# A change to a kernel

A Trainium2 kernel in Tile for eight cores. Each change is traced through the code before it is run; then its result is given, and at the end why.

## The inputs

From the reference program:

~~~python
kernel_name = 'mk_adj_resnorm_d4_adj_r2_1aa055'
~~~

The reference program's inputs, by name, type and shape, before any split over the cores:

~~~text
x: bfloat16 [8, 1024, 128]
adj: bfloat16 [8, 1024, 1024]
nodemask: bfloat16 [8, 1024]
L0_gnn_Wq: bfloat16 [128, 128]
L0_gnn_Wk: bfloat16 [128, 128]
L0_gnn_Wv: bfloat16 [128, 128]
L0_gnn_Wo: bfloat16 [128, 128]
L0_gnn_bo: bfloat16 [128]
L1_gnn_W_w: bfloat16 [128, 128]
L1_gnn_W_b: bfloat16 [128]
L1_gnn_a_w: bfloat16 [256]
L1_gnn_a_b: bfloat16 [1]
L2_gnn_W: bfloat16 [128, 128]
L2_gnn_bW: bfloat16 [128]
L2_gnn_wai: bfloat16 [1, 128]
L2_gnn_bai: bfloat16 [1]
L2_gnn_waj: bfloat16 [1, 128]
L2_gnn_baj: bfloat16 [1]
L3_gnn_W: bfloat16 [128, 128]
L3_gnn_b: bfloat16 [128]
~~~

## The kernel

This version passes the check below. Lines that stand in the diff are not repeated here, as marked.

~~~python
import contextlib
import concourse.bass as bass
from concourse import mybir
from concourse.libnrt import PhysicalAddress, get_dma_mask_from_physical, logical_to_physical_core_id
from concourse.masks import make_identity
BF = mybir.dt.bfloat16
F32 = mybir.dt.float32
ACT = mybir.ActivationFunctionType
OP = mybir.AluOpType
PSUM = bass.MemoryType.PSUM
EPS = 1e-5
def input_shard_spec():
    ax = ("core_a", "core_b", "hbm")
    return {
        "x": (ax, None, None),
        "adj": (ax, None, None),
        "nodemask": (ax, None),
    }
def kernel(tc, ins, outs):
    nc = tc.nc
    out = outs[0]
    NB = 8
    pe, dve, act, pool = nc.tensor, nc.vector, nc.scalar, nc.gpsimd
    QBS = [(0, 1), (1, 1), (2, 2), (4, 2), (6, 2)]
    with contextlib.ExitStack() as es:
        cst = es.enter_context(tc.tile_pool(name="cst", bufs=1))
        big = es.enter_context(tc.tile_pool(name="big", bufs=1))
        wk = es.enter_context(tc.tile_pool(name="wk", bufs=2))
        sm = es.enter_context(tc.tile_pool(name="sm", bufs=4))
        ep = es.enter_context(tc.tile_pool(name="ep", bufs=9))
# ... lines 31 to 43 stand in the diff
            return v.rearrange("p (a b) -> p a b", b=shape[2]) if len(shape) == 3 else v
# ... lines 45 to 50 stand in the diff
        wnames = ["L0_gnn_Wq", "L0_gnn_Wk", "L0_gnn_Wv", "L0_gnn_Wo", "L1_gnn_W_w", "L2_gnn_W", "L3_gnn_W"]
        act.dma_start(wn[1][:], ins[wnames[1]][:, :])
        act.dma_start(wn[0][:], ins[wnames[0]][:, :])
        act.preload_act_table_set("natural_log_exp_and_others")
        ident = cst.tile([128, 128], BF, name="ident")
        make_identity(nc, ident[:])
        cen = cst.tile([128, 128], BF, name="cen")
        pool.tensor_scalar(cen[:], ident[:], 1.0 / 128.0, None, op0=OP.subtract)
        av = ins["adj"][0, :, :].rearrange("(p b) j -> p b j", b=NB)
        an = [None] * NB
        for b0, nb in [(0, 1)]:
            t = big.tile([128, nb, 1024], BF, name=f"an{b0}")
            nc.sync.dma_start(t[:], av[:, b0:b0 + nb, :])
            for i in range(nb):
                an[b0 + i] = t[:, i, :]
        nc.sync.dma_start(wn[2][:], ins[wnames[2]][:, :])
        for b0, nb in [(1, 2), (3, 2), (5, 3)]:
            t = big.tile([128, nb, 1024], BF, name=f"an{b0}")
            nc.sync.dma_start(t[:], av[:, b0:b0 + nb, :])
            for i in range(nb):
                an[b0 + i] = t[:, i, :]
        for i in range(3, 7):
            nc.sync.dma_start(wn[i][:], ins[wnames[i]][:, :])
        cols = cst.tile([128, 8], BF, name="cols")
        nc.sync.dma_start(cols[:, 0:1], ins["L1_gnn_a_w"][128:256].unsqueeze(1))
        nc.sync.dma_start(cols[:, 1:2], ins["L2_gnn_wai"][0, :].unsqueeze(1))
        nc.sync.dma_start(cols[:, 2:3], ins["L2_gnn_waj"][0, :].unsqueeze(1))
        nc.sync.dma_start(cols[:, 3:4], ins["L2_gnn_bW"][:].unsqueeze(1))
        nc.sync.dma_start(cols[:, 4:5], ins["L2_gnn_bai"][:].partition_broadcast(128))
        nc.sync.dma_start(cols[:, 5:6], ins["L2_gnn_baj"][:].partition_broadcast(128))
        rows = cst.tile([1, 4, 128], BF, name="rows")
        for i, n in enumerate(["L0_gnn_bo", "L1_gnn_W_b", "L2_gnn_bW", "L3_gnn_b"]):
            nc.sync.dma_start(rows[:, i, :], ins[n][:].unsqueeze(0))
        pid = nc.sync.partition_id()
        nmask = cst.tile([128, NB], BF, name="nmask")
        nc.sync.dma_start(nmask[:], ins["nodemask"][0, :].rearrange("(p b) -> p b", b=NB))
        ones1 = cst.tile([1, 128], BF, name="ones1")
        dve.memset(ones1[:], 1.0)
        epst = cst.tile([128, 2], F32, name="epst")
        dve.memset(epst[:, 0:1], EPS)
        dve.memset(epst[:, 1:2], 1.0 + 1e-8)
        hmb = cst.tile([128, 8, 256], BF, name="hmb")
        hm = cst.tile([128, 8], F32, name="hm")
        dve.memset(hm[:], 1.0)
# ... lines 95 to 102 stand in the diff
        kT = [big.tile([128, 512], BF, name=f"kT{i}") for i in range(2)]
        qmp = tc.alloc_tile_pool(name="qmp", bufs=1)
        qm = [qmp.tile([128, 8, 128 * nb], BF, name=f"qm{i}") for i, (b0, nb) in enumerate(QBS)]
        vp = [big.tile([128, 4, 8, 17], BF, name=f"vp{i}") for i in range(2)]
        AT = big.tile([128, NB, 1024], BF, name="AT")
        WT = big.tile([128, NB, 1024], BF, name="WT")
        MT = big.tile([128, NB, 1024], BF, name="MT")
        hs = big.tile([128, NB, 129], F32, name="hs")
        y1 = big.tile([128, NB, 128], BF, name="y1")
        x1b = big.tile([128, NB, 128], F32, name="x1b")
        g1 = big.tile([128, NB, 130], BF, name="g1")
        bias_bc = cst.tile([128, 2, 128], F32, name="bias_bc")
        wTa = big.tile([128, 4, 132], BF, name="wTa")
        rowc = cst.tile([1, 3, 132], BF, name="rowc")
        def tr(ps_ap, in_ap):
            pe.transpose(ps_ap, in_ap, ident[:])
        def xTb(b):
            return xT[b // 4][:, (b % 4) * 128:(b % 4 + 1) * 128]
        def kTb(b):
            return kT[b // 4][:, (b % 4) * 128:(b % 4 + 1) * 128]
        psS = tc.alloc_tile_pool(name="psS", bufs=3, space=PSUM)
# ... lines 124 to 130 stand in the diff
        for b in range(4):
            tr(px0[:, b, :], x_nat[:, b, :])
# ... lines 133 to 139 stand in the diff
        qs0 = wk.tile([128, 256], BF, name="qs0", tag="qs")
        dve.tensor_copy(qs0[:, 0:128], pq[:])
        act.copy(kT[0][:, 0:128], pk[:, 0:128])
        for h in range(2):
            dve.tensor_tensor(out=qm[0][:, 4 * h:4 * h + 4, :], in0=hmb[:, 4 * h:4 * h + 4, 0:128], in1=qs0[:, 0:128].unsqueeze(1).to_broadcast([128, 4, 128]), op=OP.mult)
        pe.matmul(pk[:, 128:512], lhsT=wqk[:, 0, :], rhs=xT[0][:, 128:512], start=True, stop=True)
        act.copy(kT[0][:, 128:512], pk[:, 128:512])
        px1 = psS.tile([128, 4, 128], BF, name="px1", tag="s")
# ... lines 148 to 234 stand in the diff
            pool.tensor_tensor(out=cab[:, 1:2], in0=cols[:, 4:5], in1=cols[:, 5:6], op=OP.add)
# ... lines 236 to 281 stand in the diff
            for i in range(nb):
# ... lines 283 to 303 stand in the diff
                act.activation(ef[:, b0 + i:b0 + i + 1], src[i][:, 128:129], ACT.Exp, scale=rs1[:, b0 + i:b0 + i + 1])
            for i in range(nb):
# ... lines 306 to 320 stand in the diff
                for g in range(nb):
                    units.append((qi, b0, nb, kt, g))
        NU = len(units)
        sc, pt_, accs = {}, {}, {}
        def emit_qk(u):
            qi, b0, nb, kt, g = units[u]
            nh = 8 // nb
            s = psS.tile([128, nh, 128 * nb], F32, name="s", tag="s")
            for w in range(2):
                hh = nh // 2
                pe.matmul(s[:, hh * w:hh * (w + 1), :], lhsT=kTb(kt), rhs=qm[qi][:, g * nh + hh * w:g * nh + hh * (w + 1), :], start=True, stop=True)
            sc[u] = s
        def emit_exp(u):
            qi, b0, nb, kt, g = units[u]
            nh = 8 // nb
            e = ep.tile([128, nh, 128 * nb], BF, name="e", tag="e")
            act.activation(e[:], sc.pop(u)[:], ACT.Exp, scale=0.25)
            pt_[u] = e
        def emit_wt(u, eng):
            qi, b0, nb, kt, g = units[u]
            nh = 8 // nb
            e = pt_[u]
            p = pp.tile([128, nh, 128 * nb], BF, name="p", tag="p")
            eng.tensor_tensor(
                out=p[:], in0=e[:],
                in1=WT[:, kt, b0 * 128:(b0 + nb) * 128].unsqueeze(1).to_broadcast([128, nh, 128 * nb]), op=OP.mult)
            pt_[u] = p
        def emit_av(u):
            qi, b0, nb, kt, g = units[u]
            nh = 8 // nb
            if kt == 0 and g == 0:
                accs[qi] = psA.tile([128, 2, 8, 17], F32, name="acc", tag="acc")
            acc = accs[qi]
            p = pt_.pop(u)
            for hh in range(nh):
                for i in range(nb):
                    pe.matmul(
# ... lines 358 to 424 stand in the diff
        ini = cst.tile([1, 2, 130], BF, name="ini")
        dve.memset(ini[:], 0.0)
        dve.memset(ini[:, :, 128:129], 1e-30)
        def new_acc(name, init):
            t = [psL.tile([128, 2, 130], F32, name=f"{name}{g}", tag=f"pa{g}") for g in range(4)]
            for g in range(4):
                pe.matmul(t[g][:], lhsT=ones1[:], rhs=init, start=True, stop=False, skip_group_check=True)
            return t
        def agg(pa, c, w, lhs, rhs, stop):
            for b in range(8):
                pe.matmul(pa[b // 2][:, b % 2, 0:w], lhsT=lhs(c, b), rhs=rhs, start=False, stop=stop, skip_group_check=True)
        zin = cst.tile([1, 2, 130], BF, name="zin")
        dve.memset(zin[:], 0.0)
# ... lines 438 to 444 stand in the diff
        x2 = big.tile([128, NB, 128], BF, name="x2")
        y2 = big.tile([128, NB, 128], BF, name="y2")
        g2 = big.tile([128, NB, 130], BF, name="g2")
        dis = cst.tile([128, NB], F32, name="dis")
        G = big.tile([128, 1024], BF, name="G")
        Fp = cst.tile([128, NB], F32, name="Fp")
        H = cst.tile([128, NB], F32, name="H")
        rd1 = cst.tile([128, NB], F32, name="rd1")
        ss2 = cst.tile([128, NB], F32, name="ss2")
        rs2 = cst.tile([128, NB], F32, name="rs2")
        db = big.tile([128, NB, 128], F32, name="db")
        x2T = big.tile([128, NB, 128], BF, name="x2T")
        def square(src, acc_):
            junk = wk.tile([128, 128], BF, name="junk", tag="junk", bufs=4)
            act.activation(junk[:], src, ACT.Square, accum_out=acc_)
        for g in range(4):
            bs = slice(2 * g, 2 * g + 2)
            dve.reciprocal(rd1[:, bs], pa[g][:, :, 128])
            for b in (2 * g, 2 * g + 1):
                dve.scalar_tensor_tensor(out=y2[:, b, :], in0=pa[g][:, b % 2, 0:128], scalar=rd1[:, b:b + 1], in1=x1b[:, b, :], op0=OP.mult, op1=OP.add)
                square(y2[:, b, :], ss2[:, b:b + 1])
            act.activation(rs2[:, bs], ss2[:, bs], ACT.Ln, scale=1.0 / 128.0, bias=epst[:, 0:1])
            act.activation(rs2[:, bs], rs2[:, bs], ACT.Exp, scale=-0.5)
            for b in (2 * g, 2 * g + 1):
                dve.tensor_scalar(x2[:, b, :], y2[:, b, :], rs2[:, b:b + 1], None, op0=OP.mult)
            pt = psL.tile([128, 2, 128], BF, name="pt", tag=f"x{g % 2}")
            for i in range(2):
                tr(pt[:, i, :], x2[:, 2 * g + i, :])
            dve.tensor_copy(x2T[:, bs, :], pt[:])
            if g % 2:
                pg = psA.tile([128, 512], F32, name="pg", tag="acc")
                pe.matmul(pg[:], lhsT=va[:], rhs=x2T[:, 2 * g - 2:2 * g + 2, :], start=True, stop=True)
# ... lines 477 to 483 stand in the diff
                act.activation(H[:, b:b + 1], pz[:, 128:129], ACT.Exp, scale=0.8)
                if i == 0:
                    act.activation(g2[:, b, 0:128], pz[:, 0:128], ACT.Copy, scale=Fp[:, b:b + 1])
                else:
                    dve.tensor_scalar(g2[:, b, 0:128], pz[:, 0:128], Fp[:, b:b + 1], None, op0=OP.mult)
            pool.tensor_copy(g2[:, bs, 128], Fp[:, bs])
        nH = cst.tile([128, NB], F32, name="nH")
        g2h = big.tile([128, NB, 130], BF, name="g2h")
        RELU = {1: pool, 2: dve, 4: pool, 5: dve, 7: dve}
        for c in RELU:
            pool.tensor_scalar(nH[:, c:c + 1], H[:, c:c + 1], -1.0, None, op0=OP.mult)
        for c in RELU:
            pool.tensor_scalar(g2h[:, c, 0:129], g2[:, c, 0:129], H[:, c:c + 1], None, op0=OP.mult)
        pa2 = new_acc("pb", ini[:])
        for c in range(8):
            t2 = ep.tile([128, 1024], BF, name="t2", tag="e")
            if c in RELU:
                act.activation(t2[:], G[:], ACT.Relu, bias=nH[:, c:c + 1])
            else:
                dve.tensor_scalar(t2[:], G[:], H[:, c:c + 1], None, op0=OP.max)
            p2 = pp.tile([128, 1024], BF, name="p2", tag="p")
            RELU.get(c, dve).tensor_tensor(out=p2[:], in0=t2[:], in1=MT[:, c, :], op=OP.mult)
            if c in RELU:
                agg(pa2, c, 129, lambda c, b: MT[:, c, b * 128:(b + 1) * 128], g2h[:, c, 0:129], False)
            agg(pa2, c, 129, lambda c, b: p2[:, b * 128:(b + 1) * 128], g2[:, c, 0:129], c == 7)
        for g in range(4):
            bs = slice(2 * g, 2 * g + 2)
            act.activation(dis[:, bs], pa[g][:, :, 129], ACT.Ln, bias=epst[:, 1:2])
        act.activation(dis[:], dis[:], ACT.Exp, scale=-0.5)
        for b in range(NB):
            pool.tensor_scalar(db[:, b, :], bias_bc[:, 1, :], dis[:, b:b + 1], None, op0=OP.mult)
        x3 = big.tile([128, NB, 128], BF, name="x3")
        y3 = big.tile([128, NB, 128], BF, name="y3")
        g3 = big.tile([128, NB, 128], BF, name="g3")
        ss3 = cst.tile([128, NB], F32, name="ss3")
        rs3 = cst.tile([128, NB], F32, name="rs3")
        rd3 = cst.tile([128, NB], F32, name="rd3")
        dr3 = cst.tile([128, NB], F32, name="dr3")
        mdis = cst.tile([128, NB], F32, name="mdis")
        y3T = big.tile([128, NB, 128], BF, name="y3T")
        pool.tensor_tensor(out=mdis[:], in0=dis[:], in1=nmask[:], op=OP.mult)
        for g in range(4):
            bs = slice(2 * g, 2 * g + 2)
            dve.reciprocal(rd3[:, bs], pa2[g][:, :, 128])
            for b in (2 * g, 2 * g + 1):
                dve.scalar_tensor_tensor(out=y3[:, b, :], in0=pa2[g][:, b % 2, 0:128], scalar=rd3[:, b:b + 1], in1=x2[:, b, :], op0=OP.mult, op1=OP.add)
                square(y3[:, b, :], ss3[:, b:b + 1])
            pt = psL.tile([128, 2, 128], BF, name="pt", tag=f"x{g % 2}")
            for i in range(2):
                tr(pt[:, i, :], y3[:, 2 * g + i, :])
# ... lines 534 to 540 stand in the diff
            for b in (2 * g, 2 * g + 1):
                dve.scalar_tensor_tensor(out=g3[:, b, :], in0=pz[:, b % 2, :], scalar=dr3[:, b:b + 1], in1=db[:, b, :], op0=OP.mult, op1=OP.add)
                pool.tensor_scalar(x3[:, b, :], y3[:, b, :], rs3[:, b:b + 1], None, op0=OP.mult)
        x4 = [big.tile([128, 2, 128], BF, name=f"x4{g}") for g in range(4)]
        qmp.release()
        evp = es.enter_context(tc.tile_pool(name="evp", bufs=1))
        ev = [evp.tile([128, 7, 256], BF, name=f"ev{g}") for g in range(4)]
        ov = out[:, :, :].rearrange("r (p b) f -> p r (b f)", b=NB)
        y4 = big.tile([128, NB, 128], BF, name="y4")
        st4 = cst.tile([128, NB, 6], F32, name="st4")
        mv4 = cst.tile([128, NB, 2], F32, name="mv4")
        rs4 = cst.tile([128, NB], F32, name="rs4")
        with tc.collective(replica_groups=[list(range(8))], shared_outs=[e[:] for e in ev], sems=4) as cc:
            pa3 = new_acc("pc", zin[:])
            for c in range(8):
                agg(pa3, c, 128, ATb, g3[:, c, :], False)
                pe.matmul(pa3[c // 2][:, c % 2, 0:128], lhsT=ident[:], rhs=g3[:, c, :], start=False, stop=(c == 7), skip_group_check=True)
            for g in range(4):
                bs = slice(2 * g, 2 * g + 2)
                for b in (2 * g, 2 * g + 1):
                    rl = wk.tile([128, 128], BF, name="rl", tag="rl", bufs=4)
                    act.activation(rl[:], pa3[g][:, b % 2, 0:128], ACT.Relu, scale=mdis[:, b:b + 1])
                    dve.tensor_tensor(out=y4[:, b, :], in0=rl[:], in1=x3[:, b, :], op=OP.add)
                    dve.bn_stats(out=st4[:, b, :], in_=y4[:, b, :])
                    dve.bn_aggr(out=mv4[:, b, :], in_=st4[:, b, :])
                act.activation(rs4[:, bs], mv4[:, bs, 1], ACT.Ln, bias=epst[:, 0:1])
                act.activation(rs4[:, bs], rs4[:, bs], ACT.Exp, scale=-0.5)
                for b in (2 * g, 2 * g + 1):
                    dve.tensor_scalar(x4[g][:, b % 2, :], y4[:, b, :], mv4[:, b, 0:1], rs4[:, b:b + 1], op0=OP.subtract, op1=OP.mult)
                for arm in tc.SwitchCoreId([mybir.EngineType.Pool], n=128):
                    rank = arm.logical % 8
                    phys = [logical_to_physical_core_id(arm.logical - rank + q, arm.node_id_4, trn_type="TRN2") for q in range(8)]
                    masks = [get_dma_mask_from_physical(phys[q], phys[0]) for q in range(8)]
                    if rank:
                        pa_ = PhysicalAddress.from_phys(phys[0])
                        cc.remote_dma(ev[g][:, rank - 1, :], x4[g][:].rearrange("p b f -> p (b f)"), remote_sem=cc.sems[g],
                                      pid=pa_.pnc, routing_id=pa_.rid, dma_engine_mask=masks[rank])
                    else:
                        if g == 0:
                            cc.wait_entry_barrier(synchronizes=[])
                        cc.wait_inc(cc.sems[g], sum(bin(m).count("1") for m in masks[1:]), acquire=[ev[g][:]])
                with tc.If(pid == 0):
                    nc.sync.dma_start(ov[:, 0, g * 256:(g + 1) * 256], x4[g][:].rearrange("p b f -> p (b f)"))
                    nc.sync.dma_start(ov[:, 1:8, g * 256:(g + 1) * 256], ev[g][:])
~~~

## The check

Each version is built for the chip and then run in the instruction-level simulator with its race detector on. The run must end, and the outputs must be finite and agree with the reference within bounds. A version can fail by a data race, a semaphore race, a deadlock, NaN or inf, wrong values, a read of memory that it has not written, or a refusal by the build. The simulator fills memory that was never written with NaN and refuses most reads of bytes that still belong to an earlier tile. Tile gives a tile its slot at its first write; tiles of one tag take their slots in the order in which the code first writes them, while other ready work may be reordered; a deadlock over slots is found when the kernel is built. The race detector takes semaphore waits and drains, with what follows from them, as order. Queue order serves between TensorE's matmuls and transposes, except in the row-tile case below; on another engine it does not order a compute instruction's write after an earlier compute instruction's read, whatever the distance. It also counts as data races, when nothing orders them, two engines on one PSUM bank and 32-partition quadrant, reads included; two matmuls from different row tiles of one tiling mode into one bank and quadrant; and two Pool instructions in which different Q7 cores both read or both write the same 16 partitions, the cores being counted from each operand's start partition. A wait on an engine's compute instruction covers its earlier compute instructions. Most reads of SBUF or PSUM bytes last written under another tensor's name are refused, padding included.

## Change 1, to the kernel above

~~~diff
--- before.py
+++ after.py
@@ -31,13 +31,11 @@
         pp = es.enter_context(tc.tile_pool(name="pp", bufs=9))
         psM = es.enter_context(tc.tile_pool(name="psM", bufs=1, space=PSUM))
         mbank = psM.tile([128, 2, 256], F32, name="mbank", tag="m")
-        turn = [0]
-        def half(shape, dt):
-            turn[0] ^= 1
-            v = mbank[:, turn[0], :]
+        def half(lane, shape, dt):
             n = 1
             for d in shape[1:]:
                 n *= d
+            v = mbank[:, lane, :]
             if dt is not F32:
                 v = v.bitcast(dt)
             v = v[:, 0:n]
@@ -45,6 +43,8 @@
         psA = es.enter_context(tc.tile_pool(name="psA", bufs=1, space=PSUM))
         ms = contextlib.ExitStack()
         ms.enter_context(tc.manual_schedule())
+        wrm = cst.tile([128, 512], BF, name="wrm")
+        dve.memset(wrm[:], 0.0)
         x_nat = big.tile([128, NB, 128], BF, name="x_nat")
         nc.sync.dma_start(x_nat[:], ins["x"][0, :, :].rearrange("(p b) f -> p b f", b=NB))
         wn = [big.tile([128, 128], BF, name=f"wn{i}") for i in range(7)]
@@ -95,8 +95,6 @@
         pool.affine_select(out=hm[:], in_=hm[:], pattern=[[-16, 8]], compare_op=OP.is_ge, fill=0.0, base=0, channel_multiplier=1)
         pool.affine_select(out=hm[:], in_=hm[:], pattern=[[16, 8]], compare_op=OP.is_ge, fill=0.0, base=15, channel_multiplier=-1)
         dve.tensor_copy(hmb[:], hm[:].unsqueeze(2).to_broadcast([128, 8, 256]))
-        wrm = cst.tile([128, 512], BF, name="wrm")
-        dve.memset(wrm[:], 0.0)
         xT = [big.tile([128, 512], BF, name=f"xT{i}") for i in range(2)]
         wT = [big.tile([128, 132], BF, name=f"wT{i}") for i in range(7)]
         wqk = big.tile([128, 2, 128], BF, name="wqk")
@@ -124,7 +122,7 @@
         pwm = psS.tile([128, 512], F32, name="pwm", tag="s")
         for _ in range(7):
             pe.matmul(pwm[:], lhsT=wrm[:, 0:128], rhs=wrm[:], start=True, stop=True)
-        pw = half([128, 2, 128], BF)
+        pw = half(0, [128, 2, 128], BF)
         tr(pw[:, 0, :], wn[1][:])
         tr(pw[:, 1, :], wn[0][:])
         px0 = psA.tile([128, 4, 128], BF, name="px0", tag="acc")
@@ -133,7 +131,7 @@
         dve.tensor_copy(wqk[:], pw[:])
         dve.tensor_copy(xT[0][:, 0:128], px0[:, 0, :])
         act.copy(xT[0][:, 128:512], px0[:, 1:4, :].rearrange("p b f -> p (b f)"))
-        pq = half([128, 128], F32)
+        pq = half(1, [128, 128], F32)
         pe.matmul(pq[:], lhsT=wqk[:, 1, :], rhs=xTb(0), start=True, stop=True)
         pk = psS.tile([128, 512], F32, name="pk", tag="s")
         pe.matmul(pk[:, 0:128], lhsT=wqk[:, 0, :], rhs=xTb(0), start=True, stop=True)
@@ -148,87 +146,84 @@
         for b in range(4):
             tr(px1[:, b, :], x_nat[:, 4 + b, :])
         dve.tensor_copy(xT[1][:], px1[:].rearrange("p b f -> p (b f)"))
-        def at_block(b, eng=None):
+        def at_block(ln, b, eng=None):
             for hf in range(2):
-                pt = half([128, 4, 128], BF)
+                yield "P"
+                pt = half(ln, [128, 4, 128], BF)
                 for c in range(4):
                     tr(pt[:, c, :], an[b][:, 4 * hf + c:1024:8])
-                yield
+                yield "D"
                 dve.tensor_copy(AT[:, 4 * hf:4 * hf + 4, b * 128:(b + 1) * 128], pt[:])
                 if hf:
                     dve.tensor_scalar(WT[:, :, b * 128:(b + 1) * 128], AT[:, :, b * 128:(b + 1) * 128], 1e-6, None, op0=OP.add)
-                yield
             if eng is None:
-                yield
+                yield "D"
             (eng or dve).tensor_scalar(MT[:, :, b * 128:(b + 1) * 128], AT[:, :, b * 128:(b + 1) * 128], 0.0, None, op0=OP.is_gt)
-            if eng is None:
-                yield
-        def q_block(qi):
+        def q_block(ln, qi):
             b0, nb = QBS[qi]
-            pq = half([128, 256], F32)
+            yield "P"
+            pq = half(ln, [128, 256], F32)
             for i in range(nb):
                 pe.matmul(pq[:, i * 128:(i + 1) * 128], lhsT=wqk[:, 1, :], rhs=xTb(b0 + i), start=True, stop=True)
-            yield
+            yield "D"
             qs = wk.tile([128, 256], BF, name="qs", tag="qs")
             dve.tensor_copy(qs[:, 0:128 * nb], pq[:, 0:128 * nb])
-            yield
-            yield
+            yield "D"
             dve.tensor_tensor(out=qm[qi][:], in0=hmb[:, :, 0:128 * nb], in1=qs[:, 0:128 * nb].unsqueeze(1).to_broadcast([128, 8, 128 * nb]), op=OP.mult)
-            yield
-        def k_half1():
+        def k_half1(ln):
             for hf in range(2):
-                pk = half([128, 256], F32)
+                yield "P"
+                pk = half(ln, [128, 256], F32)
                 pe.matmul(pk[:], lhsT=wqk[:, 0, :], rhs=xT[1][:, hf * 256:(hf + 1) * 256], start=True, stop=True)
-                yield
+                yield "D"
                 dve.tensor_copy(kT[1][:, hf * 256:(hf + 1) * 256], pk[:])
-                yield
-        def v_quarter(q):
+        def v_quarter(ln, q):
             if q == 0:
+                yield "P"
                 pool.memset(vp[0][:, :, :, 16:17], 1.0)
                 pool.memset(vp[1][:, :, :, 16:17], 1.0)
-                pw = half([128, 128], BF)
+                pw = half(ln, [128, 128], BF)
                 tr(pw[:], wn[2][:])
-                yield
+                yield "D"
                 dve.tensor_copy(wT[2][:, 0:128], pw[:])
-                yield
             hf, o = q // 2, 2 * (q % 2)
-            pv = half([128, 2, 128], F32)
+            yield "P"
+            pv = half(ln, [128, 2, 128], F32)
             for b in range(2):
                 pe.matmul(pv[:, b, :], lhsT=xT[hf][:, (o + b) * 128:(o + b + 1) * 128], rhs=wT[2][:, 0:128], start=True, stop=True)
-            yield
+            yield "D"
             dve.tensor_copy(vp[hf][:, o:o + 2, :, 0:16], pv[:].rearrange("p b (h d) -> p b h d", d=16))
-            yield
         wai_bc = cst.tile([128, 128], BF, name="wai_bc")
         bw_bc = cst.tile([128, 128], BF, name="bw_bc")
         wsum = cst.tile([128, 1], BF, name="wsum")
         va = cst.tile([128, 128], BF, name="va")
         cab = cst.tile([128, 2], F32, name="cab")
-        def weights_a():
+        def weights(ln):
             for o in (0, 2):
-                pw2 = half([128, 2, 128], F32)
+                yield "P"
+                pw2 = half(ln, [128, 2, 128], F32)
                 for i in range(2):
                     pe.matmul(pw2[:, i, :], lhsT=wn[3 + o + i][:], rhs=(cen if o + i < 3 else ident)[:], start=True, stop=True)
-                yield
+                yield "D"
                 dve.tensor_copy(wTa[:, o:o + 2, 0:128], pw2[:])
-                if not o:
-                    yield
-            pool.tensor_copy(wai_bc[:], cols[:, 1:2].to_broadcast([128, 128]))
-            pool.tensor_copy(bw_bc[:], cols[:, 3:4].to_broadcast([128, 128]))
-            pool.tensor_tensor(out=wsum[:], in0=cols[:, 1:2], in1=cols[:, 2:3], op=OP.add)
+            yield "D"
+            dve.tensor_copy(wai_bc[:], cols[:, 1:2].to_broadcast([128, 128]))
+            dve.tensor_copy(bw_bc[:], cols[:, 3:4].to_broadcast([128, 128]))
+            dve.tensor_tensor(out=wsum[:], in0=cols[:, 1:2], in1=cols[:, 2:3], op=OP.add)
             rsum = cst.tile([1, 3], F32, name="rsum")
             dve.tensor_reduce(out=rsum[:], in_=rows[:, 0:3, :], axis=mybir.AxisListType.X, op=OP.add)
-            pool.tensor_scalar(rsum[:], rsum[:], 1.0 / 128.0, None, op0=OP.mult)
-            pool.memset(rowc[:], 0.0)
+            yield "D"
+            dve.tensor_scalar(rsum[:], rsum[:], 1.0 / 128.0, None, op0=OP.mult)
+            dve.memset(rowc[:], 0.0)
             for i in range(3):
-                pool.tensor_scalar(rowc[:, i, 0:128], rows[:, i, :], rsum[:, i:i + 1], None, op0=OP.subtract)
-            yield
-        def weights_b():
-            pr = half([128, 136], F32)
+                dve.tensor_scalar(rowc[:, i, 0:128], rows[:, i, :], rsum[:, i:i + 1], None, op0=OP.subtract)
+            yield "P"
+            pr = half(ln, [128, 136], F32)
             pe.matmul(pr[:, 132:133], lhsT=wn[4][:], rhs=cols[:, 0:1], start=True, stop=True)
             pe.matmul(pr[:, 133:134], lhsT=wn[5][:], rhs=cols[:, 2:3], start=True, stop=True)
             pe.matmul(pr[:, 0:128], lhsT=wn[5][:], rhs=wai_bc[:], start=True, stop=True)
             pe.matmul(pr[:, 128:129], lhsT=bw_bc[:], rhs=wsum[:], start=True, stop=True)
-            yield
+            yield "D"
             dve.tensor_copy(wTa[:, 1:3, 128], pr[:, 132:134])
             dve.tensor_copy(va[:], pr[:, 0:128])
             dve.tensor_copy(cab[:, 0:1], pr[:, 128:129])
@@ -236,46 +231,47 @@
             pool.tensor_tensor(out=cab[:, 1:2], in0=cab[:, 1:2], in1=cab[:, 0:1], op=OP.add)
             pool.tensor_scalar(cab[:, 1:2], cab[:, 1:2], -0.8, None, op0=OP.mult)
             pool.memset(g1[:, :, 129:130], 1.0)
-            yield
-            pb = half([128, 2, 128], F32)
+            yield "P"
+            pb = half(ln, [128, 2, 128], F32)
             pe.matmul(pb[:, 0, :], lhsT=ones1[:], rhs=rowc[:, 1, 0:128], start=True, stop=True)
             pe.matmul(pb[:, 1, :], lhsT=ones1[:], rhs=rows[:, 3, :], start=True, stop=True)
-            yield
+            yield "D"
             dve.tensor_copy(bias_bc[:], pb[:])
-            yield
         st1 = cst.tile([128, NB, 6], F32, name="st1")
         rs1 = cst.tile([128, NB], F32, name="rs1")
         ef = cst.tile([128, NB], F32, name="ef")
-        def post0(qi, acc):
+        def post0(ln, qi, acc):
             b0, nb = QBS[qi]
             bs = slice(b0, b0 + nb)
+            last = qi == len(QBS) - 1
+            yield "D"
             r = sm.tile([128, 2, 8], F32, name="r", tag="r")
             dve.reciprocal(r[:, 0:nb, :], acc[:, 0:nb, :, 16])
             at = wk.tile([128, 2, 8, 16], BF, name="at", tag="at")
             dve.tensor_tensor(
                 out=at[:, 0:nb].rearrange("p a h d -> p (a h) d"), in0=acc[:, 0:nb, :, 0:16].rearrange("p a h d -> p (a h) d"),
                 in1=r[:, 0:nb].rearrange("p a h -> p (a h)").unsqueeze(2).to_broadcast([128, nb * 8, 16]), op=OP.mult)
-            yield
-            yield
-            pt2 = half([128, 2, 128], BF)
+            yield "D"
+            yield "P"
+            pt2 = half(ln, [128, 2, 128], BF)
             for i in range(nb):
                 tr(pt2[:, i, :], at[:, i, :, :].rearrange("p h d -> p (h d)"))
-            yield
+            yield "D"
             atT = wk.tile([128, 2, 128], BF, name="atT", tag="atT")
             dve.tensor_copy(atT[:, 0:nb], pt2[:, 0:nb])
-            yield
-            po = half([128, 2, 128], F32)
+            yield "P"
+            po = half(ln, [128, 2, 128], F32)
             for i in range(nb):
                 pe.matmul(po[:, i, :], lhsT=xTb(b0 + i), rhs=cen[:], start=True, stop=False)
                 pe.matmul(po[:, i, :], lhsT=ones1[:], rhs=rowc[:, 0, 0:128], start=False, stop=False)
                 pe.matmul(po[:, i, :], lhsT=atT[:, i, :], rhs=wTa[:, 0, 0:128], start=False, stop=True)
-            yield
+            yield "D"
             dve.tensor_copy(y1[:, bs, :], po[:, 0:nb])
-            yield
-            pt3 = half([128, 2, 128], BF)
+            yield "P"
+            pt3 = half(ln, [128, 2, 128], BF)
             for i in range(nb):
                 tr(pt3[:, i, :], y1[:, b0 + i, :])
-            yield
+            yield "D"
             yT = wk.tile([128, 2, 128], BF, name="yT", tag="yT")
             dve.tensor_copy(yT[:, 0:nb], pt3[:, 0:nb])
             mv = sm.tile([128, 2, 2], F32, name="mv", tag="mv")
@@ -283,21 +279,24 @@
                 dve.bn_stats(out=st1[:, b0 + i, :], in_=y1[:, b0 + i, :])
             for i in range(nb):
                 dve.bn_aggr(out=mv[:, i, :], in_=st1[:, b0 + i, :])
-            yield
-            last = qi == len(QBS) - 1
             src = []
-            for i in range(nb):
-                ph = half([128, 129], F32)
-                pe.matmul(ph[:], lhsT=yT[:, i, :], rhs=wTa[:, 1, 0:129], start=True, stop=True)
-                src.append(ph[:])
-                if not last:
-                    yield
+            if last:
+                yield "P"
+                ph = psA.tile([128, 2, 129], F32, name="ph", tag="acc")
+                for i in range(nb):
+                    pe.matmul(ph[:, i, :], lhsT=yT[:, i, :], rhs=wTa[:, 1, 0:129], start=True, stop=True)
+                    src.append(ph[:, i, :])
+            else:
+                for i in range(nb):
+                    yield "P"
+                    ph = half(ln, [128, 129], F32)
+                    pe.matmul(ph[:], lhsT=yT[:, i, :], rhs=wTa[:, 1, 0:129], start=True, stop=True)
+                    yield "D"
                     dve.tensor_copy(hs[:, b0 + i, :], ph[:])
-                    src[i] = hs[:, b0 + i, :]
-                    yield
-            if not last:
-                yield
-                yield
+                    src.append(hs[:, b0 + i, :])
+                yield "A"
+                yield "A"
+            yield "A"
             act.activation(rs1[:, bs], mv[:, 0:nb, 1], ACT.Ln, bias=epst[:, 0:1])
             act.activation(rs1[:, bs], rs1[:, bs], ACT.Exp, scale=-0.5)
             for i in range(nb):
@@ -306,15 +305,17 @@
                 b = b0 + i
                 pool.tensor_scalar(x1b[:, b, :], y1[:, b, :], rs1[:, b:b + 1], None, op0=OP.mult)
                 pool.tensor_tensor(out=x1b[:, b, :], in0=x1b[:, b, :], in1=bias_bc[:, 0, :], op=OP.add)
-            yield
             if not last:
-                yield
-                yield
+                yield "A"
+                yield "A"
+            yield "D"
             for i in range(nb):
                 b = b0 + i
                 dve.tensor_scalar(g1[:, b, 0:128], src[i][:, 0:128], rs1[:, b:b + 1], ef[:, b:b + 1], op0=OP.mult, op1=OP.mult)
-            (pool if not last else act).__getattribute__("tensor_copy" if not last else "copy")(g1[:, bs, 128], ef[:, bs])
-            yield
+            if last:
+                act.copy(g1[:, bs, 128], ef[:, bs])
+            else:
+                pool.tensor_copy(g1[:, bs, 128], ef[:, bs])
         units = []
         for qi, (b0, nb) in enumerate(QBS):
             for kt in range(8):
@@ -358,67 +359,84 @@
                         acc[:, i, g * nh + hh, :], lhsT=p[:, hh, i * 128:(i + 1) * 128],
                         rhs=vp[kt // 4][:, kt % 4, g * nh + hh, :],
                         start=(kt == 0 and g == 0 and hh == 0 and i == 0), stop=(kt == 7), skip_group_check=True)
-        bg = []
-        cur = []
-        def add(deadline, steps, gen):
-            bg.append([deadline, steps, gen])
-            bg.sort(key=lambda t: t[0])
-        def step_bg():
-            while cur or bg:
-                if not cur:
-                    cur.append(bg.pop(0))
-                try:
-                    next(cur[0][2])
-                    cur[0][1] -= 1
+        class Lane:
+            def __init__(self):
+                self.todo, self.cur, self.kind, self.deadline = [], None, None, None
+            def add(self, begin, deadline, gen):
+                self.todo.append((begin, deadline, gen))
+            def load(self, u):
+                if self.cur is None and self.todo and self.todo[0][0] <= u:
+                    _, self.deadline, self.cur = self.todo.pop(0)
+                    self.kind = next(self.cur)
+                return self.cur is not None
+            def step(self, u, kinds):
+                if self.load(u) and self.kind in kinds:
+                    try:
+                        self.kind = next(self.cur)
+                    except StopIteration:
+                        self.cur = None
                     return True
-                except StopIteration:
-                    cur.pop()
-            return False
-        def backlog():
-            return sum(max(t[1], 0) for t in cur + bg)
-        add(0, 4, at_block(0, pool))
-        add(2, 4, k_half1())
-        add(5, 4, q_block(1))
-        add(6, 4, v_quarter(0))
-        add(8, 2, v_quarter(1))
-        add(9, 4, at_block(1, pool))
-        add(10, 2, v_quarter(2))
-        add(12, 2, v_quarter(3))
-        start = {7: [(14, 4, lambda: q_block(2)), (16, 4, lambda: at_block(2, pool)), (17, 4, lambda: at_block(3, pool)),
-                     (19, 4, weights_a), (20, 4, weights_b)],
-                 17: [(30, 4, lambda: q_block(3)), (32, 6, lambda: at_block(4)), (33, 6, lambda: at_block(5))],
-                 33: [(46, 4, lambda: q_block(4)), (48, 6, lambda: at_block(6)), (49, 6, lambda: at_block(7))]}
-        post_deadline = {0: 28, 1: 38, 2: 56, 3: 70}
+                return False
+            def force(self, u):
+                while (self.cur is not None and self.deadline <= u) or (self.cur is None and self.todo and self.todo[0][1] <= u):
+                    self.step(10 ** 6, "PDA")
+            def drain(self):
+                while self.cur is not None or self.todo:
+                    self.step(10 ** 6, "PDA")
+        LA, LB = Lane(), Lane()
+        LA.add(-1, 0, at_block(0, 0, pool))
+        LA.add(-1, 5, q_block(0, 1))
+        LA.add(0, 9, at_block(0, 1, pool))
+        LA.add(6, 13, q_block(0, 2))
+        LA.add(8, 16, at_block(0, 2, pool))
+        LA.add(9, 17, at_block(0, 3))
+        LA.add(11, 24, weights(0))
+        LA.add(18, 29, q_block(0, 3))
+        LA.add(20, 32, at_block(0, 4))
+        LA.add(24, 33, at_block(0, 5))
+        LA.add(34, 45, q_block(0, 4))
+        LA.add(36, 48, at_block(0, 6))
+        LA.add(41, 49, at_block(0, 7))
+        LB.add(-1, 2, k_half1(1))
+        for q in range(4):
+            LB.add(-1, 6 + 2 * q, v_quarter(1, q))
         ALAG = 6
         for u in range(3):
             emit_qk(u)
-        for _ in range(3):
-            step_bg()
+        for _ in range(2):
+            for k in "PD":
+                LA.step(-1, k)
+                LB.step(-1, k)
         for u in range(NU + ALAG):
-            for d, n, f in start.get(u, ()):
-                add(d, n, f())
-            while any(t[0] <= u for t in cur + bg) and step_bg():
-                pass
+            LA.force(u)
+            LB.force(u)
             if u < NU:
                 emit_exp(u)
             if u and u + 2 < NU:
                 emit_qk(u + 2)
-            step_bg()
+            LA.step(u, "P")
+            LB.step(u, "P")
             if 0 <= u - 1 < NU:
                 emit_wt(u - 1, pool if (u % 3 == 1 and 4 < u < NU - 6) else dve)
-            step_bg()
-            if backlog() > 14:
-                step_bg()
+            LA.step(u, "D")
+            LB.step(u, "DA")
+            if u < 8:
+                for k in "PD":
+                    LA.step(u, k)
+                    LB.step(u, k)
             if 0 <= u - ALAG < NU:
                 ua = u - ALAG
                 emit_av(ua)
                 qi, b0, nb, kt, g = units[ua]
                 if kt == 7 and g == nb - 1 and qi < len(QBS) - 1:
-                    pg_ = post0(qi, accs[qi])
-                    next(pg_)
-                    add(post_deadline[qi], 14 + 3 * nb, pg_)
-        while step_bg():
-            pass
+                    pg_ = post0(1, qi, accs[qi])
+                    if qi == 0:
+                        LA.force(24)
+                    LB.add(u, 200, pg_)
+                    LB.step(u, "D")
+                    LB.step(u, "D")
+        LA.drain()
+        LB.drain()
         ms.close()
         psS.release()
         psL = es.enter_context(tc.tile_pool(name="psL", bufs=1, space=PSUM))
@@ -438,7 +456,7 @@
         def ATb(c, b):
             return AT[:, c, b * 128:(b + 1) * 128]
         pa = new_acc("pa", zin[:])
-        for _ in post0(len(QBS) - 1, accs[len(QBS) - 1]):
+        for _ in post0(1, len(QBS) - 1, accs[len(QBS) - 1]):
             pass
         for c in range(8):
             agg(pa, c, 130, ATb, g1[:, c, :], c == 7)
@@ -477,7 +495,7 @@
                 act.activation(G[:, (g // 2) * 512:(g // 2 + 1) * 512], pg[:], ACT.Exp, scale=-0.8, bias=cab[:, 1:2])
             for i in range(2):
                 b = 2 * g + i
-                pz = half([128, 129], F32)
+                pz = half(i, [128, 129], F32)
                 pe.matmul(pz[:], lhsT=ones1[:], rhs=rowc[:, 2, 0:129], start=True, stop=False)
                 pe.matmul(pz[:], lhsT=x2T[:, b, :], rhs=wTa[:, 2, 0:129], start=False, stop=True)
                 act.activation(Fp[:, b:b + 1], pz[:, 128:129], ACT.Exp, scale=0.2)
@@ -534,7 +552,7 @@
             act.copy(y3T[:, bs, :], pt[:])
             act.activation(rs3[:, bs], ss3[:, bs], ACT.Ln, scale=1.0 / 128.0, bias=epst[:, 0:1])
             act.activation(rs3[:, bs], rs3[:, bs], ACT.Exp, scale=-0.5)
-            pz = half([128, 2, 128], F32) if g % 2 else psA.tile([128, 2, 128], F32, name="pz", tag="acc")
+            pz = half(0, [128, 2, 128], F32) if g % 2 else psA.tile([128, 2, 128], F32, name="pz", tag="acc")
             for i in range(2):
                 pe.matmul(pz[:, i, :], lhsT=y3T[:, 2 * g + i, :], rhs=wTa[:, 3, 0:128], start=True, stop=True)
             dve.tensor_tensor(out=dr3[:, bs], in0=dis[:, bs], in1=rs3[:, bs], op=OP.mult)
~~~

### Trace

1. Hunks, in order.
- `half` takes a lane; `mbank[:, lane, :]`, two 1 KiB halves of one PSUM bank, tag "m".
- `wrm` and its memset move up on VectorE.
- `pw`, `px0`, `pq` take fixed lanes 0 and 1.
- The generators take `ln` and yield kinds "P", "D", "A". `weights_a` and `weights_b` merge, and several Pool ops go to VectorE.
- `post0`: lane halves, and for the last block `ph` in `psA`, tag "acc" (bufs=1).
- The scheduler: `Lane` objects LA (lane 0) and LB (lane 1) replace `bg`/`cur`; `post0` is queued on LB instead of being advanced by `next(pg_)`.
- Tail: `post0(1, ...)`, `half(i, ...)`, `half(0, ...)`.

2. Lanes share one bank. Could a `start=True` in one lane destroy a group in the other? The only multi-matmul group in the background work is `po`, and its three matmuls for each `i` are emitted between one `yield "P"` and the next `yield "D"`. TensorE writes land in issue order, as the Trainium skill's PSUM page states, so no foreign `start=True` falls inside. Every other group here is one matmul or one transpose. Could an engine read the bank while PE writes the other half? Both halves are one tensor, `mbank`, and same-bank pairs on two engines within a tensor are serialised. Closed.

3. Moved ops. `dve.tensor_copy(wai_bc[:], cols[...])` and `dve.memset(rowc[:], 0.0)` are plain SBUF work, legal on VectorE. `wrm` is still written, under its own name, before `pwm` reads it.

4. Lane LB at the start. `k_half1` has four steps (P D P D), `v_quarter(0)` four, and the other three quarters two each. The pre-loop makes two rounds of P and D: `k_half1` is done. At u=0 the ordinary P and D plus the extra pair finish quarter 0; u=1 finishes quarters 1 and 2; u=2 finishes quarter 3. The first `emit_av` is at u=6, so `vp` is ready. `kT[1]` is first needed by unit 4, emitted at u=2. Closed.

5. Lane LA. The pre-loop completes `at_block(0)`; u=0 does `q_block(1)`; u=1 `at_block(1)`; u=6 `q_block(2)`; u=8 and 9 `at_block(2)`; u=10 to 12 `at_block(3)`. `weights` starts at u=13. `qm[1]` is wanted by unit 8 at u=6, `WT` block 1 by `emit_wt(8)` at u=9; both are written earlier in program order. At the end of u=13 `LA.force(24)` runs the rest of `weights` (deadline 24) before `post0` for qi=0, so `wTa` and `rowc` precede their reads.

6. The `acc` slot. `psA` has bufs=1 and `emit_av` does `accs[qi] = psA.tile(..., tag="acc")` at `kt == 0 and g == 0`. The safe order has the old accumulator's readers, `dve.reciprocal(r...)` and the `at` multiply, emitted before that. Formerly `next(pg_)` did so at once. Do `LB.add(u, 200, pg_)` and two `LB.step(u, "D")` do the same? Only if LB is idle at that point.

7. Block ends. Units: qi=0 is 0–7, qi=1 is 8–15, qi=2 is 16–31, qi=3 is 32–47, qi=4 is 48–63. With `ALAG = 6`, the last `emit_av` of qi=0 is at u=13, of qi=1 at u=21, of qi=2 at u=37, of qi=3 at u=53.
At u=13 LB is empty: the first "D" step emits the reciprocal and `at`, the second passes the empty stage and leaves kind "P". `emit_av(8)` follows at u=14. Correct for qi=0.

8. `post0` for qi=0 (nb=1) from u=14, one P and one "DA" step per u: u=14 `pt2`, `atT`; u=15 `po`, `y1`; u=16 `pt3`, `yT`; u=17 `ph`, `hs`, leaving the first "A". There are three "A" yields before the activations, then two "A" and one "D". u=18 passes the first A, u=19 the second, u=20 the third with the activations, u=21 the fourth. At the end of u=21 the kind is still "A", the fifth.

9. At u=21, `post0` for qi=1 is appended. Both `LB.step(u, "D")` calls meet `cur` = the old generator with kind "A": `self.kind in kinds` is false, so neither does anything. Does `force` rescue it? Its deadline is 200 and so is that of the running one; no.
At u=22 the "DA" step only turns kind to "D". Then `emit_av(16)` runs: qi=2, kt=0, g=0, a new `acc` tile, first written by PE. At u=23 `g1` is written and the generator ends. Only at u=24 is `post0` for qi=1 loaded, and its `dve.reciprocal` reads `accs[1]`.

10. Is that only a delay, since VectorE is a separate queue? The region is under `tc.manual_schedule()`. PE stalls at `emit_av(16)` until the old `acc` is released, which needs the reciprocal. LA: `q_block(3)` at u=18 and 19, `at_block(4)` at u=20 to 22, `at_block(5)` (begin 24) at u=24. So at u=24 `LA.step(u, "P")` emits transposes after `emit_av(16)` on PE, and `LA.step(u, "D")` emits `dve.tensor_copy(AT..., pt)` on them before `LB.step(u, "DA")` emits the reciprocal. VectorE therefore waits on PE transposes, PE waits on the `acc` slot, and the slot waits on a later VectorE instruction. In emitted order this is a cycle.

11. Later blocks, briefly. `post0` for qi=1 begins at u=24 and would end at u=35, before u=37; for qi=2 it begins at u=37 and ends near u=48, before u=53. Only the hand-over at u=21 collides. The last block's `ph` in "acc" comes after its `acc` was read, and `pg` later reuses the slot after `src` is read. Both orders are sound.

12. Weighing. Lanes, bank bits, moved engines and deadlines close. The slot order of `acc` at u=22 against u=24 does not: the new accumulator takes the single slot before the old one's readers in program order, with a closed wait cycle through `at_block(5)`. It follows from the step counts rather than from timing. The forecast is a deadlock over the slot, found when the kernel is built; the remaining doubt is whether the builder could move the reciprocal ahead.

Verdict before the run: it deadlocks (chance of passing: 7 in 100).

### Result

The version deadlocked.

~~~text
concourse.bass_interp.DeadlockException: Deadlock detected!
Tile acc_702 (needed by I-703, InstMatmult from kernel.py::358) is waiting for a slot of tag 'acc' (without tag= or offset=, a tile's tag is its name) of pool 'psA' (bufs=1); all of that tag's slots are held by acc_547.
If the tiles on a line above must be live at the same time, raise bufs= for their tag or give some of them another tag.
Core 0, ins I-704, InstMatmult from kernel.py::358 deadlocked waiting for instruction I-703, InstMatmult from kernel.py::358 to start in instruction I-704
Core 0, ins I-705, InstMatmult from kernel.py::358 deadlocked waiting for instruction I-703, InstMatmult from kernel.py::358 to start in instruction I-705
Core 0, ins I-707, InstMatmult from kernel.py::358 deadlocked waiting for instruction I-705, InstMatmult from kernels/tile_own_c
~~~

## Trying a fix

Steps 9 and 10 found it: `acc_702`, first written by I-703 at line 358, is qi=2's accumulator, and `acc_547` is qi=1's, whose readers are still queued. Both readers must be emitted at hand-over, whatever `LB` is doing. The message's last line is cut.

~~~diff
--- before.py
+++ after.py
@@ -433,7 +433,7 @@
                     if qi == 0:
                         LA.force(24)
+                    next(pg_)
+                    next(pg_)
                     LB.add(u, 200, pg_)
-                    LB.step(u, "D")
-                    LB.step(u, "D")
         LA.drain()
         LB.drain()
~~~

The second `next(pg_)` emits the reciprocal and the `at` multiply at u=13, 21, 37 and 53, before the next `acc`. `Lane.load` then resumes at kind "P". For qi=1 the rest runs from u=24 to 33, clear of u=37. At most two `at` tiles are live, which its two slots hold. The remaining risk is a race or wrong value in the moved VectorE work or the lanes, hidden by the deadlock; none shows in the printed lines. Chance of passing: 88 in 100.

The patched version passed the check.

The pass confirms that emitting both readers at the hand-over removes the deadlock. The patched version was not run on a chip. The cause's "must be emitted at hand-over" is too strict: anywhere before `emit_av(16)` at u=22 would serve, as would finishing the `post0` of qi=0 on `LB` first. The patch cures the fault and gives up no part of the change; at the other hand-overs it emits the same order as before.

## Why change 1 failed

`psA` has `bufs=1`, so all tiles of tag 'acc' share one slot, and a new accumulator cannot take it until the old one's readers are through. Under `tc.manual_schedule()` those readers therefore may not stand on VectorE behind an instruction that waits for PE work emitted after the new tile's first write, as the `AT` copy of `at_block(5)` does at u=24. Before the change, the single `next(pg_)` emitted the reciprocal and the `at` multiply at the end of each block but the last, whatever other background work was still unfinished.

On a chip. The build stops while the instructions are being ordered, so no program exists and nothing reaches a chip.

The trace in hindsight. Two details are false. Step 1 says that `px0` takes a fixed lane, but `px0` is a `psA` tile of tag "acc", on a line that the diff leaves unchanged; only `pw` and `pq` take lanes 0 and 1 there. Step 6's "Only if LB is idle" is too strict: if the running generator had only its last "D" stage left, the first `LB.step(u, "D")` would end it and the second would emit both readers. Nothing later rests on either detail. Steps 8 to 10 decided the case and hold. Recounted, the lane schedules of steps 4 and 5, the ends at u=13, 21, 37 and 53, and the finishes at u=35 and 48 hold too. The result settles the doubt in step 12: the builder did not move the reciprocal ahead. Step 11's claim that only the hand-over at u=21 collides rests on the count; the patched version does not test it, since it changes the hand-over for every block.

To carry over. When a generator that frees a tile whose tag has no spare slot is queued behind another instead of being advanced at once, count the steps the running one still needs, and check that the freeing reads are emitted before the next tile's first write.
